# A change to a kernel

A Trainium2 kernel in Tile for eight cores. Each change is traced through the code before it is run; then its result is given, and at the end why.

## The inputs

From the reference program:

~~~python
kernel_name = 'mk_adj_resnorm_d4_adj_r2_b4bfcc'
~~~

The reference program's inputs, by name, type and shape, before any split over the cores:

~~~text
x: bfloat16 [128, 128, 128]
adj: bfloat16 [128, 128]
L0_gnn_Wg0: bfloat16 [128, 128]
L0_gnn_bg0: bfloat16 [128]
L0_gnn_Wg1: bfloat16 [128, 128]
L0_gnn_bg1: bfloat16 [128]
L0_gnn_Wih: bfloat16 [4, 512, 128]
L0_gnn_Whh: bfloat16 [4, 512, 128]
L0_gnn_bih: bfloat16 [4, 512]
L0_gnn_bhh: bfloat16 [4, 512]
L1_gnn_W: bfloat16 [128, 384]
L2_gnn_W1: bfloat16 [256, 128]
L2_gnn_b1: bfloat16 [256]
L2_gnn_g1: bfloat16 [256]
L2_gnn_be1: bfloat16 [256]
L2_gnn_W2: bfloat16 [128, 256]
L2_gnn_b2: bfloat16 [128]
L2_gnn_g2: bfloat16 [128]
L2_gnn_be2: bfloat16 [128]
L3_gnn_W: bfloat16 [3, 128, 128]
L3_gnn_bias: bfloat16 [128]
~~~

## The kernel

This version passes the check below. Lines that stand in the diff are not repeated here, as marked.

~~~python
from concourse import mybir, bass
from concourse.kernels.custom_comms.mesh import tile_mesh_allgather_device
bf = mybir.dt.bfloat16
f32 = mybir.dt.float32
A = mybir.ActivationFunctionType
O = mybir.AluOpType
X = mybir.AxisListType.X
GROUPS = [list(range(8))]
EPS = 1e-5
NEG = -1e30
def input_shard_spec():
    return {"x": (("core_a", "core_b", "hbm"), None, None)}
def kernel(tc, ins, outs):
    nc = tc.nc
    ins = {k: v[tuple(slice(None) for _ in v.shape)] for k, v in ins.items()}
    V, S, G, T = nc.vector, nc.scalar, nc.gpsimd, nc.tensor
    with (
# ... lines 18 to 56 stand in the diff
        nc.sync.dma_start(out=w1[:], in_=ins["L2_gnn_W1"].rearrange("(a c) d -> c a d", c=128))
        w2 = cp.tile([128, 256], bf, name="w2")
        nc.sync.dma_start(out=w2[:], in_=ins["L2_gnn_W2"])
        w3 = cp.tile([128, 3, 128], bf, name="w3")
        nc.sync.dma_start(out=w3[:], in_=ins["L3_gnn_W"].rearrange("k f o -> f k o"))
        bnp = cp.tile([6, 128], bf, name="bnp")
        nc.sync.dma_start(out=bnp[0:2, :], in_=ins["L2_gnn_g1"].rearrange("(a c) -> a c", c=128))
        nc.sync.dma_start(out=bnp[2:4, :], in_=ins["L2_gnn_be1"].rearrange("(a c) -> a c", c=128))
        nc.sync.dma_start(out=bnp[4:5, :], in_=ins["L2_gnn_g2"].unsqueeze(0))
        nc.sync.dma_start(out=bnp[5:6, :], in_=ins["L2_gnn_be2"].unsqueeze(0))
        b3 = cp.tile([1, 128], bf, name="b3")
# ... lines 68 to 114 stand in the diff
                V.tensor_scalar(dst, p3[:], 0.0, None, O.max)
# ... lines 116 to 205 stand in the diff
            for b in range(4):
                V.bn_stats(st[:, b, :], src4[:, b, :])
# ... lines 208 to 274 stand in the diff
                        o0 = (bb * 4 + h) * 33
                        T.matmul(po[:, o0 : o0 + 33], pT[h][:, b * 128 : (b + 1) * 128], va[:, b, h, :], start=(bb == 0 and h == 0), stop=(bb == 1 and h == 3))
                pov = po[:, 0:264].rearrange("p (a c) -> p a c", c=33)
                rc = wp.tile([128, 8], f32, name="rc")
# ... lines 279 to 285 stand in the diff
                    O.add,
# ... lines 287 to 333 stand in the diff
        V.memset(ones1[:], 1.0)
        an = cp.tile([128, 128], f32, name="an")
        anT = cp.tile([128, 128], f32, name="anT")
        V.tensor_tensor(an[:], adj[:], ident[:], O.add)
        V.tensor_tensor(anT[:], adjT[:], ident[:], O.add)
        ad = cp.tile([128, 128], f32, name="ad")
        V.tensor_tensor(ad[:], adj[:], ident[:], O.mult)
        dg = cp.tile([128, 4], f32, name="dg")
        V.reduce_sum(dg[:, 0:1], an[:], axis=X)
        V.reduce_sum(dg[:, 1:2], anT[:], axis=X)
        V.reduce_sum(dg[:, 2:3], ad[:], axis=X)
        deg = cp.tile([128, 1], f32, name="deg")
        V.tensor_tensor(deg[:], dg[:, 0:1], dg[:, 1:2], O.add)
        deg2 = cp.tile([128, 1], f32, name="deg2")
        V.tensor_tensor(deg2[:], deg[:], dg[:, 2:3], O.subtract)
        V.tensor_scalar(deg2[:], deg2[:], -1.0, None, O.add)
        dinv = cp.tile([128, 1], f32, name="dinv")
# ... lines 351 to 363 stand in the diff
        T.transpose(pw[:, 384:512], w2[:, 128:256], ident[:])
# ... lines 365 to 371 stand in the diff
        V.tensor_tensor(a3[:, 0, :], adjT[:], ident[:], O.mult)
        G.affine_select(out=a3[:, 1, :], in_=adjT[:], compare_op=O.is_gt, fill=0.0, base=0, pattern=[[-1, 128]], channel_multiplier=1)
# ... lines 374 to 391 stand in the diff
                V.bn_aggr(mv[:, k, :], stats[:, k, :, :].rearrange("p a b -> p (a b)"))
            snd = cp.tile([128, nh, 2], f32, name="snd" + tag)
            V.tensor_copy(snd[:, :, 0], mv[:, :, 0])
            V.tensor_tensor(snd[:, :, 1], mv[:, :, 0], mv[:, :, 0], O.mult)
            V.tensor_tensor(snd[:, :, 1], snd[:, :, 1], mv[:, :, 1], O.add)
            rcv = cp.tile([128, 8, nh * 2], f32, name="rcv" + tag)
            tile_mesh_allgather_device(
                tc, rcv[:], snd[:].rearrange("p a b -> p (a b)"), "R p f -> S p R f", replica_groups=GROUPS
            )
            sm = cp.tile([128, nh, 2], f32, name="sm" + tag)
            V.tensor_reduce(sm[:].rearrange("p a b -> p (a b)"), rcv[:].rearrange("p r f -> p f r"), X, O.add)
            V.tensor_scalar(sm[:], sm[:], 0.125, None, O.mult)
            ve = cp.tile([128, nh], f32, name="bve" + tag)
            V.tensor_tensor(ve[:], sm[:, :, 0], sm[:, :, 0], O.mult)
            V.tensor_tensor(ve[:], sm[:, :, 1], ve[:], O.subtract)
            V.tensor_scalar(ve[:], ve[:], 0.0, EPS, O.max, O.add)
            rs = cp.tile([128, nh], f32, name="brs" + tag)
            G.tensor_tensor(rs[:], ve[:], nhalf[:, 0:nh], O.pow)
            return mv, sm, rs
        mv1, sm1, rs1 = combine(st1, 2, "1")
        sc1 = cp.tile([128, 2], f32, name="sc1")
        V.tensor_tensor(sc1[:], rs1[:], bnc[:, 0:2], O.mult)
        bi1 = cp.tile([128, 2], f32, name="bi1")
        V.tensor_tensor(bi1[:], sm1[:, :, 0], sc1[:], O.mult)
        V.tensor_tensor(bi1[:], bnc[:, 2:4], bi1[:], O.subtract)
        nb1 = cp.tile([128, 2], f32, name="nb1")
        V.tensor_scalar(nb1[:], bi1[:], -1.0, None, O.mult)
        st2 = cp.tile([128, 1, 4, 6], f32, name="st2")
        oT = cp.tile([128, 16, 128], bf, name="oT")
        pos = []
# ... lines 422 to 428 stand in the diff
                    S.activation(hq[:], pz[:], A.Relu, bias=bi1[:, 0:1], scale=sc1[:, 0:1])
# ... lines 430 to 436 stand in the diff
            V.bn_stats(st2[:, 0, q, :], pos[q])
        mv2, sm2, rs2 = combine(st2, 1, "2")
        nlm = cp.tile([128, 1], f32, name="nlm")
        V.tensor_scalar(nlm[:], mv2[:, 0, 0:1], -1.0, None, O.mult)
        for q in range(4):
            S.activation(oT[:, 4 * q : 4 * q + 4, :].rearrange("p a b -> p (a b)"), pos[q], A.Identity, bias=nlm[:])
        sc2 = cp.tile([128, 1], f32, name="sc2")
        V.tensor_tensor(sc2[:], rs2[:], bnc[:, 4:5], O.mult)
        bi2 = cp.tile([128, 1], f32, name="bi2")
        V.tensor_tensor(bi2[:], sm2[:, :, 0], mv2[:, 0, 0:1], O.subtract)
        V.tensor_tensor(bi2[:], bi2[:], sc2[:], O.mult)
        V.tensor_tensor(bi2[:], bnc[:, 5:6], bi2[:], O.subtract)
        d2 = cp.tile([128, 128], bf, name="d2")
        V.tensor_scalar(d2[:], cen[:], sc2[:], None, O.mult)
        b2 = cp.tile([128, 128], bf, name="b2")
        V.tensor_copy(b2[:], bi2[:].to_broadcast([128, 128]))
        outb = cp.tile([128, 16, 128], bf, name="outb")
        every = cp.tile([128, 4, 8, 512], bf, name="every")
        for q in range(4):
            qs = slice(4 * q, 4 * q + 4)
            py = misc()
            T.matmul(py[:], ident[:], x2[:, qs, :].rearrange("p a b -> p (a b)"), start=True, stop=False)
            T.matmul(py[:], b2[:], cen4[:].rearrange("p a b -> p (a b)"), start=False, stop=False)
            for b in range(4):
                T.matmul(py[:, b * 128 : (b + 1) * 128], oT[:, 4 * q + b, :], d2[:], start=False, stop=(b == 3))
            py4 = py[:].rearrange("p (a b) -> p a b", b=128)
            mv, rstd = ln_stats(py4, "3")
            x3 = wp.tile([128, 4, 128], bf, name="x3")
            V.tensor_tensor(x3[:], py4, rstd[:].unsqueeze(2).to_broadcast([128, 4, 128]), O.mult)
            yk = wp.tile([128, 4, 3, 128], bf, name="yk")
            for bp in range(2):
                for bb in range(2):
                    pk = misc()
                    T.matmul(pk[:, 0:384], x3[:, bp * 2 + bb, :], a3[:].rearrange("p a b -> p (a b)"), start=True, stop=True)
                    eng = S.copy if bb == 0 else V.tensor_copy
                    eng(yk[:, 2 * bp + bb, :, :].rearrange("p k i -> p (k i)"), pk[:, 0:384])
            po = misc()
            T.matmul(po[:], ident[:], x3[:].rearrange("p a b -> p (a b)"), start=True, stop=False)
            T.matmul(po[:], ones1[:], b34[:].rearrange("p a b -> p (a b)"), start=False, stop=False)
            for b in range(4):
                for k in range(3):
                    T.matmul(po[:, b * 128 : (b + 1) * 128], yk[:, b, k, :], w3[:, k, :], start=False, stop=(b == 3 and k == 2))
            po4 = po[:].rearrange("p (a b) -> p a b", b=128)
            mv, rstd = ln_stats(po4, "4")
            nms = wp.tile([128, 4], f32, name="nms")
            V.tensor_tensor(nms[:], mv[:, :, 0], rstd[:], O.mult)
            V.tensor_scalar(nms[:], nms[:], -1.0, None, O.mult)
            for b in range(4):
                if b % 2 == 0:
                    S.activation(outb[:, 4 * q + b, :], po4[:, b, :], A.Identity, bias=nms[:, b : b + 1], scale=rstd[:, b : b + 1])
                else:
                    V.tensor_scalar(outb[:, 4 * q + b, :], po4[:, b, :], mv[:, b, 0:1], rstd[:, b : b + 1], O.subtract, O.mult)
            tile_mesh_allgather_device(
                tc, every[:, q, :, :], outb[:, qs, :].rearrange("p a b -> p (a b)"), "R p f -> S p R f", replica_groups=GROUPS
            )
            for r in range(8):
                (nc.sync, nc.scalar)[r % 2].dma_start(
                    out=outs[0][r * 16 + 4 * q : r * 16 + 4 * q + 4, :, :].rearrange("b t d -> t b d"),
                    in_=every[:, q, r, :].rearrange("p (a b) -> p a b", b=128),
                )
~~~

## The check

Each version is built for the chip and then run in the instruction-level simulator with its race detector on. The run must end, and the outputs must be finite and agree with the reference within bounds. A version can fail by a data race, a semaphore race, a deadlock, NaN or inf, wrong values, a read of memory that it has not written, or a refusal by the build. The simulator fills memory that was never written with NaN and refuses most reads of bytes that still belong to an earlier tile. Tile gives a tile its slot at its first write; tiles of one tag take their slots in the order in which the code first writes them, while other ready work may be reordered; a deadlock over slots is found when the kernel is built.

## Change 1, to the kernel above

~~~diff
--- before.py
+++ after.py
@@ -18,39 +18,48 @@
         tc.sbuf_pool(name="const", bufs=1) as cp,
         tc.sbuf_pool(name="work", bufs=2) as wp,
         tc.sbuf_pool(name="lp", bufs=1) as lp,
-        tc.sbuf_pool(name="w4", bufs=4) as w4,
-        tc.psum_pool(name="pm", bufs=8) as pm,
+        tc.psum_pool(name="pg", bufs=4) as pgp,
+        tc.psum_pool(name="pl", bufs=1) as plp,
     ):
+        def pgt(dt=f32, n=512):
+            return pgp.tile([128, n], dt, name="pg", tag="pg")
+        def plt(k, dt=f32, n=512):
+            return plp.tile([128, n], dt, name=f"pl{k}", tag=f"pl{k}")
+        turn = [0]
+        def pla(dt=f32, n=512):
+            turn[0] += 1
+            return plt(turn[0] % 4, dt, n)
         def misc(dt=f32, n=512):
-            return pm.tile([128, n], dt, name="misc", tag="misc")
+            turn[0] += 1
+            return pgt(dt, n) if turn[0] % 2 else plt(turn[0] // 2 % 4, dt, n)
         adj = cp.tile([128, 128], bf, name="adj")
         nc.sync.dma_start(out=adj[:], in_=ins["adj"])
         x = cp.tile([128, 16, 128], bf, name="x")
-        def load_x(q):
-            nc.sync.dma_start(
+        def load_x(eng, q):
+            eng.dma_start(
                 out=x[:, 4 * q : 4 * q + 4, :], in_=ins["x"][4 * q : 4 * q + 4].rearrange("b t d -> t b d")
             )
-        load_x(0)
+        load_x(nc.sync, 0)
         wg = cp.tile([128, 2, 128], bf, name="wg")
         bg = cp.tile([1, 2, 128], bf, name="bg")
         nc.scalar.dma_start(out=wg[:, 0, :], in_=ins["L0_gnn_Wg0"])
         nc.scalar.dma_start(out=bg[:, 0, :], in_=ins["L0_gnn_bg0"].unsqueeze(0))
-        nc.scalar.dma_start(out=bg[:, 1, :], in_=ins["L0_gnn_bg1"].unsqueeze(0))
-        nc.scalar.dma_start(out=wg[:, 1, :], in_=ins["L0_gnn_Wg1"])
         wih_d = ins["L0_gnn_Wih"].rearrange("p r h -> (p r) h")
         whh_d = ins["L0_gnn_Whh"].rearrange("p r h -> (p r) h")
+        nc.scalar.dma_start(out=wg[:, 1, :], in_=ins["L0_gnn_Wg1"])
+        nc.scalar.dma_start(out=bg[:, 1, :], in_=ins["L0_gnn_bg1"].unsqueeze(0))
         wi1 = cp.tile([128, 4, 128], bf, name="wi1")
-        nc.scalar.dma_start(out=wi1[:], in_=wih_d[0:512, :].rearrange("(g u) h -> u g h", u=128))
-        bl = cp.tile([16, 2, 128], bf, name="bl")
-        nc.scalar.dma_start(out=bl[:, 0, :], in_=ins["L0_gnn_bih"].rearrange("p (g u) -> (p g) u", u=128))
-        nc.scalar.dma_start(out=bl[:, 1, :], in_=ins["L0_gnn_bhh"].rearrange("p (g u) -> (p g) u", u=128))
-        load_x(1)
+        nc.sync.dma_start(out=wi1[:], in_=wih_d[0:512, :].rearrange("(u k) h -> u k h", k=4))
+        bl = cp.tile([8, 4, 128], bf, name="bl")
+        nc.scalar.dma_start(out=bl[0:4, :, :], in_=ins["L0_gnn_bih"].rearrange("p (g u) -> g p u", u=128))
+        nc.scalar.dma_start(out=bl[4:8, :, :], in_=ins["L0_gnn_bhh"].rearrange("p (g u) -> g p u", u=128))
+        load_x(nc.sync, 1)
         wih = cp.tile([128, 12, 128], bf, name="wih")
         whh = cp.tile([128, 12, 128], bf, name="whh")
-        load_x(2)
         nc.sync.dma_start(out=wih[:], in_=wih_d[512:2048, :].rearrange("(u k) h -> u k h", k=12))
-        load_x(3)
+        load_x(nc.sync, 2)
         nc.sync.dma_start(out=whh[:], in_=whh_d[512:2048, :].rearrange("(u k) h -> u k h", k=12))
+        load_x(nc.sync, 3)
         wqkv = cp.tile([128, 384], bf, name="wqkv")
         nc.sync.dma_start(out=wqkv[:], in_=ins["L1_gnn_W"])
         w1 = cp.tile([128, 2, 128], bf, name="w1")
@@ -68,47 +77,50 @@
         nc.sync.dma_start(out=b3[:], in_=ins["L3_gnn_bias"].unsqueeze(0))
         S.preload_act_table(A.Exp)
         ident = cp.tile([128, 128], bf, name="ident")
-        V.memset(ident[:], 0.0)
+        G.memset(ident[:], 0.0)
         G.affine_select(out=ident[:], in_=ident[:], compare_op=O.not_equal, fill=1.0, base=0, pattern=[[-1, 128]], channel_multiplier=1)
         onec = cp.tile([128, 1], bf, name="onec")
         V.memset(onec[:], 1.0)
         nhalf = cp.tile([128, 16], f32, name="nhalf")
         V.memset(nhalf[:], -0.5)
+        ind = cp.tile([8, 4, 512], bf, name="ind")
+        V.memset(ind[:], 0.0)
+        for base in (1, 5, -3):
+            G.affine_select(out=ind[:], in_=ind[:], compare_op=O.not_equal, fill=1.0, base=base, pattern=[[1, 4], [0, 512]], channel_multiplier=-1)
+        SLOT = {1: 0, 2: 1, 3: 2, 0: 3}
+        GATE = [1, 2, 3, 0]
         adjT = cp.tile([128, 128], bf, name="adjT")
-        pt = misc(bf, 1024)
+        pt = pgt(bf, 1024)
         T.transpose(pt[:, 0:128], adj[:], ident[:])
         V.tensor_copy(adjT[:], pt[:, 0:128])
         rs4 = cp.tile([1, 4, 128], bf, name="rs4")
-        pr = misc()
+        pr = pgt()
         T.matmul(pr[0:1, 0:128], onec[:], adjT[:], start=True, stop=True)
         V.tensor_copy(rs4[:], pr[0:1, 0:128].unsqueeze(1).to_broadcast([1, 4, 128]))
         bg4 = cp.tile([1, 4, 128], bf, name="bg4")
         V.tensor_copy(bg4[:], bg[:, 0, :].unsqueeze(1).to_broadcast([1, 4, 128]))
-        hT = [cp.tile([128, 8, 128], bf, name=f"hT{k}") for k in range(2)]
+        hT = [cp.tile([128, 4, 128], bf, name=f"hT{k}") for k in range(4)]
         def gcn(q):
-            p0 = misc()
+            p0 = pgt()
             for b in range(4):
                 T.matmul(p0[:, b * 128 : (b + 1) * 128], x[:, 4 * q + b, :], adjT[:], start=(b == 0), stop=(b == 3))
             a0 = wp.tile([128, 512], bf, name="a0")
             V.tensor_copy(a0[:], p0[:])
-            p1 = misc()
+            p1 = pgt()
             T.matmul(p1[:], rs4[:, 0, :], bg4[:].rearrange("p a b -> p (a b)"), start=True, stop=False)
             for b in range(4):
                 T.matmul(p1[:, b * 128 : (b + 1) * 128], a0[:, b * 128 : (b + 1) * 128], wg[:, 0, :], start=False, stop=(b == 3))
             h1 = wp.tile([128, 512], bf, name="h1")
-            if q < 2:
-                S.activation(h1[:], p1[:], A.Relu)
-            else:
-                V.tensor_scalar(h1[:], p1[:], 0.0, None, O.max)
-            p2 = misc()
+            S.activation(h1[:], p1[:], A.Relu)
+            p2 = pgt()
             for b in range(4):
                 T.matmul(p2[:, b * 128 : (b + 1) * 128], h1[:, b * 128 : (b + 1) * 128], adjT[:], start=(b == 0), stop=(b == 3))
             a1 = wp.tile([128, 512], bf, name="a1")
             V.tensor_copy(a1[:], p2[:])
-            p3 = misc()
+            p3 = pgt()
             T.matmul(p3[:], bg[:, 1, :], rs4[:].rearrange("p a b -> p (a b)"), start=True, stop=False)
             T.matmul(p3[:], wg[:, 1, :], a1[:], start=False, stop=True)
-            dst = hT[q // 2][:, 4 * (q % 2) : 4 * (q % 2) + 4, :].rearrange("p a b -> p (a b)")
+            dst = hT[q][:].rearrange("p a b -> p (a b)")
             if q < 2:
                 S.activation(dst, p3[:], A.Relu)
             else:
@@ -116,90 +128,100 @@
         wi1T = cp.tile([128, 4, 128], bf, name="wi1T")
         wihT = cp.tile([128, 12, 128], bf, name="wihT")
         whhT = cp.tile([128, 12, 128], bf, name="whhT")
-        bias = cp.tile([128, 16], f32, name="bias")
         def prep1():
-            p = misc(bf, 1024)
-            for g in range(4):
-                T.transpose(p[:, g * 128 : (g + 1) * 128], wi1[:, g, :], ident[:])
-            S.copy(wi1T[:].rearrange("p a b -> p (a b)"), p[:, 0:512])
-            pb = misc()
-            T.matmul(pb[:, 0:16], bl[:, 0, :], ident[0:16, 0:16], start=True, stop=False)
-            T.matmul(pb[:, 0:16], bl[:, 1, :], ident[0:16, 0:16], start=False, stop=True)
-            for g in range(4):
-                V.tensor_scalar(bias[:, g::4], pb[:, g:16:4], 1.0 if g == 2 else 0.5, None, O.mult)
+            V.tensor_scalar(blg[:], bl[:], gsc[:], None, O.mult)
+            p = pgt(bf, 1024)
+            for k in range(4):
+                T.transpose(p[:, k * 128 : (k + 1) * 128], wi1[:, k, :], ident[:])
+            S.copy(wi1T[:].rearrange("p a b -> p (a b)").rearrange("p (u k) -> p k u", k=4), p[:, 0:512].rearrange("p (a b) -> p a b", b=128))
+            V.tensor_scalar(wi1T[:, 2, :], wi1T[:, 2, :], 2.0, None, O.mult)
+        blg = cp.tile([8, 4, 128], bf, name="blg")
+        gsc = cp.tile([8, 1], f32, name="gsc")
+        V.memset(gsc[:], 1.0)
+        for base in (-2, -6):
+            G.affine_select(out=gsc[:], in_=gsc[:], compare_op=O.not_equal, fill=2.0, base=base, pattern=[[0, 1]], channel_multiplier=1)
         def prep2():
             for dst, src in ((wihT, wih), (whhT, whh)):
                 dv = dst[:].rearrange("p a b -> p (a b)").rearrange("p (u k) -> p k u", k=12)
                 for k0 in (0, 8):
                     n = min(8, 12 - k0)
-                    p = misc(bf, 1024)
+                    p = pgt(bf, 1024)
                     for j in range(n):
                         T.transpose(p[:, j * 128 : (j + 1) * 128], src[:, k0 + j, :], ident[:])
                     S.copy(dv[:, k0 : k0 + n, :], p[:, : n * 128].rearrange("p (a b) -> p a b", b=128))
-        def act_gate(out, ps, g, p):
-            S.activation(out, ps, A.Tanh, bias=bias[:, (p - 1) * 4 + g : (p - 1) * 4 + g + 1], scale=1.0 if g == 2 else 0.5)
-        def half_plus(eng, t):
-            eng.tensor_scalar(t, t, 0.5, 0.5, O.mult, O.add)
+                V.tensor_scalar(dst[:, 2::4, :], dst[:, 2::4, :], 2.0, None, O.mult)
         def ltile(n, name):
-            pool = wp if name[0:2] in ("c_", "hs") else lp
-            return pool.tile([128, n], bf, name=name, tag=name)
-        def lstm1(q):
-            hh = hT[q // 2][:, 4 * (q % 2) : 4 * (q % 2) + 4, :].rearrange("p a b -> p (a b)")
-            sfx = f"_{q % 2 + 2 * (q // 2)}"
-            gt = {}
-            for g in (0, 2, 3):
-                ps = misc()
-                T.matmul(ps[:], wi1T[:, g, :], hh, start=True, stop=True)
-                gt[g] = ltile(512, f"p{g}" + sfx)
-                act_gate(gt[g][:], ps[:], g, 1)
-            half_plus(V, gt[0][:])
-            half_plus(G, gt[3][:])
-            c = ltile(512, "pc" + sfx)
-            V.tensor_tensor(c[:], gt[0][:], gt[2][:], O.mult)
-            tcn = ltile(512, "pt" + sfx)
-            S.activation(tcn[:], c[:], A.Tanh)
-            V.tensor_tensor(hh, gt[3][:], tcn[:], O.mult)
-        def lstm(hf):
-            for p in range(2, 5):
-                nw = 128 // p
-                n = 8 * nw
-                cc = hs = None
-                for s in range(p):
-                    xin = hT[hf][:, :, s : s + p * (nw - 1) + 1 : p]
-                    order = [0, 2] + ([1] if s else []) + [3]
-                    gt = ltile(4 * 512, f"g_{hf}")
-                    slot = {0: 0, 1: 1, 3: 2, 2: 3}
-                    gv = {g: gt[:, slot[g] * n : slot[g] * n + n] for g in range(4)}
-                    ps = None
-                    per = 512 // n
-                    for j, g in enumerate(order):
-                        if j % per == 0:
-                            ps = misc()
-                        o = ps[:, (j % per) * n : (j % per) * n + n]
-                        kk = (p - 2) * 4 + g
-                        T.matmul(o.rearrange("p (a b) -> p a b", b=nw), wihT[:, kk, :], xin, start=(j % per == 0), stop=(s == 0), skip_group_check=True)
-                        if s:
-                            T.matmul(o, whhT[:, kk, :], hs[:, :n], start=False, stop=True, skip_group_check=True)
-                        act_gate(gv[g], o, g, p)
-                    half_plus(V, gt[:, 0 : (2 * n if s else n)])
-                    half_plus(G, gv[3])
-                    c = ltile(512, f"c_{hf}")
-                    if s == 0:
-                        V.tensor_tensor(c[:, :n], gv[0], gv[2], O.mult)
-                    else:
-                        ig = ltile(512, f"ig_{hf}")
-                        V.tensor_tensor(ig[:, :n], gv[0], gv[2], O.mult)
-                        fc = ltile(512, f"fc_{hf}")
-                        V.tensor_tensor(fc[:, :n], gv[1], cc[:, :n], O.mult)
-                        V.tensor_tensor(c[:, :n], fc[:, :n], ig[:, :n], O.add)
-                    cc = c
-                    tcn = ltile(512, f"tc_{hf}")
-                    S.activation(tcn[:, :n], c[:, :n], A.Tanh)
-                    if s < p - 1:
-                        hs = ltile(512, f"hs_{hf}")
-                        V.tensor_tensor(hs[:, :n], gv[3], tcn[:, :n], O.mult)
-                    else:
-                        V.tensor_tensor(xin, gv[3].rearrange("p (a b) -> p a b", b=nw), tcn[:, :n].rearrange("p (a b) -> p a b", b=nw), O.mult)
+            return lp.tile([128, n], bf, name=name, tag=name)
+        def gates(q, p, s, xin, hs, n, gt, ps, slots):
+            k0, m = slots[0], len(slots)
+            lo = ps[:, : m * n]
+            shape = lambda a: a.rearrange("p (a b) -> p a b", b=n // 4)
+            T.matmul(lo.rearrange("p (m n) -> p m n", n=n), blg[:, p - 1, :], ind[:, k0 : k0 + m, :n], start=True, stop=False, skip_group_check=True)
+            for j, sl in enumerate(slots):
+                o = ps[:, j * n : j * n + n]
+                kk = (p - 2) * 4 + GATE[sl]
+                w = wi1T[:, GATE[sl], :] if p == 1 else wihT[:, kk, :]
+                T.matmul(shape(o), w, xin, start=False, stop=(s == 0), skip_group_check=True)
+            if s:
+                for j, sl in enumerate(slots):
+                    T.matmul(ps[:, j * n : j * n + n], whhT[:, (p - 2) * 4 + GATE[sl], :], hs, start=False, stop=True, skip_group_check=True)
+            S.activation(gt[:, k0 * n : (k0 + m) * n], lo, A.Tanh, scale=0.5)
+        def lstm(q, p):
+            nw = 128 // p
+            n = 4 * nw
+            C = hs = None
+            for s in range(p):
+                xin = hT[q][:, :, s : s + p * (nw - 1) + 1 : p]
+                gt = ltile(2048, f"gt{q}")
+                order = list(range(0 if s else 1, 4))
+                per = 512 // n
+                for j in range(0, len(order), per):
+                    gates(q, p, s, xin, hs, n, gt, plt(q) if j == 0 else pgt(), order[j : j + per])
+                gv = [gt[:, k * n : k * n + n] for k in range(4)]
+                G.tensor_scalar(gv[2], gv[2], 0.5, 0.5, O.mult, O.add)
+                Cn = wp.tile([128, 512], bf, name=f"C{q}", tag=f"C{q}")[:, :n]
+                if s == 0:
+                    V.scalar_tensor_tensor(Cn, gv[3], 1.0, gv[1], O.add, O.mult)
+                else:
+                    u = ltile(256, f"u{q}")[:, :n]
+                    w = ltile(256, f"w{q}")[:, :n]
+                    V.scalar_tensor_tensor(u, gv[0], 1.0, C, O.add, O.mult)
+                    V.scalar_tensor_tensor(w, gv[3], 1.0, gv[1], O.add, O.mult)
+                    V.scalar_tensor_tensor(Cn, u, 0.5, w, O.mult, O.add)
+                C = Cn
+                tcn = ltile(512, f"tc{q}")[:, :n]
+                S.activation(tcn, C, A.Tanh, scale=0.5)
+                if s < p - 1:
+                    hs = wp.tile([128, 256], bf, name=f"hs{q}", tag=f"hs{q}")[:, :n]
+                    V.tensor_tensor(hs, gv[2], tcn, O.mult)
+                else:
+                    V.tensor_tensor(xin, gv[2].rearrange("p (a b) -> p a b", b=nw), tcn.rearrange("p (a b) -> p a b", b=nw), O.mult)
+        cen = cp.tile([128, 128], bf, name="cen")
+        xm = cp.tile([128, 16], f32, name="xm")
+        xc = cp.tile([128, 16, 128], bf, name="xc")
+        mask4 = cp.tile([128, 4, 128], bf, name="mask4")
+        maskT4 = cp.tile([128, 4, 128], bf, name="maskT4")
+        sel = cp.tile([128, 4, 128], bf, name="sel")
+        nm = [cp.tile([128, 128], bf, name=f"nm{k}") for k in range(2)]
+        vaug = [cp.tile([128, 4, 4, 33], bf, name=f"vaug{k}") for k in range(4)]
+        def prep_attn():
+            V.tensor_scalar(cen[:], ident[:], -1.0 / 128, None, O.add)
+            for m, a, nme in ((mask4, adj, "mk0"), (maskT4, adjT, "mk1")):
+                mk = cp.tile([128, 128], bf, name=nme)
+                V.tensor_scalar(mk[:], a[:], 0.0, NEG, O.is_equal, O.mult)
+                V.tensor_copy(m[:], mk[:].unsqueeze(1).to_broadcast([128, 4, 128]))
+            G.memset(sel[:], 0.0)
+            for h in range(4):
+                G.affine_select(out=sel[:], in_=sel[:], compare_op=O.not_equal, fill=1.0, base=-32 * h, pattern=[[-1, 4], [0, 128]], channel_multiplier=1)
+            for k in range(2):
+                G.memset(nm[k][:], 0.0)
+            for k in range(4):
+                G.memset(vaug[k][:], 1.0)
+        def center(q):
+            ks = slice(4 * q, 4 * q + 4)
+            V.tensor_reduce(xm[:, ks], x[:, ks, :], X, O.add)
+            G.tensor_scalar(xm[:, ks], xm[:, ks], -1.0 / 128, None, O.mult)
+            G.tensor_tensor(xc[:, ks, :], x[:, ks, :], xm[:, ks].unsqueeze(2).to_broadcast([128, 4, 128]), O.add)
         def ln_stats(src4, name):
             st = wp.tile([128, 4, 6], f32, name="st", tag="st" + name)
             mv = wp.tile([128, 4, 2], f32, name="mv", tag="mv" + name)
@@ -208,67 +230,76 @@
             for b in range(4):
                 V.bn_aggr(mv[:, b, :], st[:, b, :])
             ve = wp.tile([128, 4], f32, name="ve", tag="ve" + name)
-            V.tensor_scalar(ve[:], mv[:, :, 1], EPS, None, O.add)
+            G.tensor_scalar(ve[:], mv[:, :, 1], EPS, None, O.add)
             rstd = wp.tile([128, 4], f32, name="rstd", tag="rstd" + name)
             G.tensor_tensor(rstd[:], ve[:], nhalf[:, 0:4], O.pow)
             return mv, rstd
         x2 = cp.tile([128, 16, 128], bf, name="x2")
+        aT = cp.tile([128, 16, 128], bf, name="aT")
+        st1 = cp.tile([128, 2, 4, 6], f32, name="st1")
         def attn(q):
+            P = pla if q == 2 else pgt
             qs = slice(4 * q, 4 * q + 4)
-            py = misc()
+            py = P()
             T.matmul(py[:], ident[:], xc[:, qs, :].rearrange("p a b -> p (a b)"), start=True, stop=False)
             for b in range(4):
-                T.matmul(py[:, b * 128 : (b + 1) * 128], hT[q // 2][:, 4 * (q % 2) + b, :], cen[:], start=False, stop=(b == 3))
+                T.matmul(py[:, b * 128 : (b + 1) * 128], hT[q][:, b, :], cen[:], start=False, stop=(b == 3))
             py4 = py[:].rearrange("p (a b) -> p a b", b=128)
             mv, rstd = ln_stats(py4, "1")
-            x1 = wp.tile([128, 4, 128], bf, name="x1")
+            x1 = wp.tile([128, 4, 128], bf, name="x1", tag=f"x1_{q}")
             V.tensor_tensor(x1[:], py4, rstd[:].unsqueeze(2).to_broadcast([128, 4, 128]), O.mult)
-            px = misc(bf, 1024)
+            yield
+            px = P(bf, 1024)
             for b in range(4):
                 T.transpose(px[:, b * 128 : (b + 1) * 128], x1[:, b, :], ident[:])
             x1T = wp.tile([128, 512], bf, name="x1T")
             V.tensor_copy(x1T[:], px[:, 0:512])
             qk = []
             for j in range(2):
-                pq = misc()
+                pq = P()
                 T.matmul(pq[:], wqkv[:, j * 128 : (j + 1) * 128], x1T[:], start=True, stop=True)
                 qt = wp.tile([128, 512], bf, name="qk", tag=f"qk{j}")
                 S.copy(qt[:], pq[:])
                 qk.append(qt)
-            pv = misc()
+            pv = P()
             for b in range(4):
                 T.matmul(pv[:, b * 128 : (b + 1) * 128], x1T[:, b * 128 : (b + 1) * 128], wqkv[:, 256:384], start=(b == 0), stop=(b == 3))
-            va = vaug[q % 2]
+            va = vaug[q]
             S.copy(va[:].rearrange("p a b c -> p (a b) c")[:, :, 0:32], pv[:].rearrange("p (a c) -> p a c", c=32))
-            nm = wp.tile([128, 16], bf, name="nm")
-            for h in range(4):
-                r = slice(32 * h, 32 * h + 32)
-                ps = misc()
+            yield
+            def scores(m4, l, r, more):
+                ps = [P() for _ in range(4)]
+                for h in range(4):
+                    T.matmul(ps[h][:], ident[:], m4[:].rearrange("p a b -> p (a b)"), start=True, stop=False, skip_group_check=True)
                 for b in range(4):
                     bs = slice(b * 128, (b + 1) * 128)
-                    T.matmul(ps[:, bs], qk[0][r, bs], qk[1][r, bs], start=(b == 0), stop=False)
-                T.matmul(ps[:], ident[:], mask4[:].rearrange("p a b -> p (a b)"), start=False, stop=True)
-                V.tensor_reduce(nm[:, 4 * h : 4 * h + 4], ps[:].rearrange("p (b j) -> p b j", j=128), X, O.max, negate=True)
-            pn = misc(bf, 1024)
-            T.transpose(pn[0:16, 0:128], nm[:], ident[:])
-            nt = nmT[q % 2]
-            V.tensor_copy(nt[0:16, :], pn[0:16, 0:128])
+                    for h in range(4):
+                        hr = slice(32 * h, 32 * h + 32)
+                        T.matmul(ps[h][:, bs], l[hr, bs], r[hr, bs], start=False, stop=not more, skip_group_check=True)
+                return ps
+            nmq = nm[q % 2]
+            for h, ps in enumerate(scores(mask4, qk[0], qk[1], False)):
+                V.tensor_reduce(nmq[:, 32 * h : 32 * h + 4], ps[:].rearrange("p (b j) -> p b j", j=128), X, O.max, negate=True)
+            yield
+            pn = P(bf, 1024)
+            T.transpose(pn[:, 0:128], nmq[:], ident[:])
+            nt = wp.tile([128, 128], bf, name="nt")
+            V.tensor_copy(nt[:], pn[:, 0:128])
+            ps = scores(maskT4, qk[1], qk[0], True)
+            for b in range(4):
+                bs = slice(b * 128, (b + 1) * 128)
+                for h in range(4):
+                    hr = slice(32 * h, 32 * h + 32)
+                    T.matmul(ps[h][:, bs], sel[hr, b, :], nt[hr, :], start=False, stop=True, skip_group_check=True)
             pT = []
             for h in range(4):
-                r = slice(32 * h, 32 * h + 32)
-                ps = misc()
-                for b in range(4):
-                    bs = slice(b * 128, (b + 1) * 128)
-                    T.matmul(ps[:, bs], qk[1][r, bs], qk[0][r, bs], start=(b == 0), stop=False)
-                T.matmul(ps[:], ident[:], maskT4[:].rearrange("p a b -> p (a b)"), start=False, stop=False)
-                for b in range(4):
-                    T.matmul(ps[:, b * 128 : (b + 1) * 128], sel[:, h * 4 + b, :], nt[:], start=False, stop=(b == 3))
                 t = wp.tile([128, 512], bf, name="pT", tag=f"pT{h}")
-                S.activation(t[:], ps[:], A.Exp, scale=32.0**-0.5)
+                S.activation(t[:], ps[h][:], A.Exp, scale=32.0**-0.5)
                 pT.append(t)
+            yield
             y2 = wp.tile([128, 4, 128], bf, name="y2")
             for bp in range(2):
-                po = misc()
+                po = P()
                 for bb in range(2):
                     b = bp * 2 + bb
                     for h in range(4):
@@ -279,7 +310,7 @@
                 V.reciprocal(rc[:], pov[:, :, 32])
                 at = wp.tile([128, 8, 32], bf, name="at")
                 V.tensor_tensor(at[:], pov[:, :, 0:32], rc[:].unsqueeze(2).to_broadcast([128, 8, 32]), O.mult)
-                V.tensor_tensor(
+                (V if q == 3 else G).tensor_tensor(
                     y2[:, 2 * bp : 2 * bp + 2, :].rearrange("p a b -> p (a b)"),
                     at[:].rearrange("p a b -> p (a b)"),
                     x1[:, 2 * bp : 2 * bp + 2, :].rearrange("p a b -> p (a b)"),
@@ -287,47 +318,34 @@
                 )
             mv, rstd = ln_stats(y2[:], "2")
             for b in range(4):
-                V.tensor_scalar(x2[:, 4 * q + b, :], y2[:, b, :], mv[:, b, 0:1], rstd[:, b : b + 1], O.subtract, O.mult)
+                (G if q < 3 and b < 2 else V).tensor_scalar(x2[:, 4 * q + b, :], y2[:, b, :], mv[:, b, 0:1], rstd[:, b : b + 1], O.subtract, O.mult)
+            yield
+            pg = P()
+            for b in range(4):
+                T.matmul(pg[:, b * 128 : (b + 1) * 128], x2[:, 4 * q + b, :], ahT[:], start=(b == 0), stop=(b == 3))
+            aq = aT[:, 4 * q : 4 * q + 4, :].rearrange("p a b -> p (a b)")
+            S.copy(aq, pg[:])
+            for hf in range(2):
+                pz = P()
+                T.matmul(pz[:], w1T[:, hf * 128 : (hf + 1) * 128], aq, start=True, stop=True)
+                V.bn_stats(st1[:, hf, q, :], pz[:])
+            yield
         gcn(0)
         prep1()
-        lstm1(0)
+        lstm(0, 1)
         gcn(1)
-        lstm1(1)
+        lstm(1, 1)
         prep2()
-        lstm(0)
-        cen = cp.tile([128, 128], bf, name="cen")
-        V.tensor_scalar(cen[:], ident[:], -1.0 / 128, None, O.add)
-        xs = cp.tile([128, 16], f32, name="xs")
-        xm = cp.tile([128, 16], f32, name="xm")
-        xc = cp.tile([128, 16, 128], bf, name="xc")
-        for k in range(2):
-            ks = slice(8 * k, 8 * k + 8)
-            V.tensor_reduce(xs[:, ks], x[:, ks, :], X, O.add)
-            V.tensor_scalar(xm[:, ks], xs[:, ks], -1.0 / 128, None, O.mult)
-            G.tensor_tensor(xc[:, ks, :], x[:, ks, :], xm[:, ks].unsqueeze(2).to_broadcast([128, 8, 128]), O.add)
-        mask4 = cp.tile([128, 4, 128], bf, name="mask4")
-        maskT4 = cp.tile([128, 4, 128], bf, name="maskT4")
-        for m, a, nme in ((mask4, adj, "mk0"), (maskT4, adjT, "mk1")):
-            mk = cp.tile([128, 128], bf, name=nme)
-            V.tensor_scalar(mk[:], a[:], 0.0, NEG, O.is_equal, O.mult)
-            V.tensor_copy(m[:], mk[:].unsqueeze(1).to_broadcast([128, 4, 128]))
-        sel = cp.tile([128, 16, 128], bf, name="sel")
-        G.memset(sel[:], 0.0)
-        G.affine_select(out=sel[:], in_=sel[:], compare_op=O.not_equal, fill=1.0, base=0, pattern=[[-1, 16], [0, 128]], channel_multiplier=1)
-        nmT = [cp.tile([128, 128], bf, name=f"nmT{k}") for k in range(2)]
-        vaug = [cp.tile([128, 4, 4, 33], bf, name=f"vaug{k}") for k in range(2)]
-        for k in range(2):
-            G.memset(nmT[k][:], 0.0)
-            G.memset(vaug[k][:], 1.0)
-        attn(0)
-        attn(1)
         gcn(2)
-        lstm1(2)
+        lstm(2, 1)
         gcn(3)
-        lstm1(3)
-        lstm(1)
-        attn(2)
-        attn(3)
+        lstm(3, 1)
+        for q in range(4):
+            for p in (2, 3, 4):
+                lstm(q, p)
+        prep_attn()
+        for q in range(4):
+            center(q)
         cen4 = cp.tile([128, 4, 128], bf, name="cen4")
         V.tensor_copy(cen4[:], cen[:].unsqueeze(1).to_broadcast([128, 4, 128]))
         ones1 = cp.tile([1, 128], bf, name="ones1")
@@ -351,13 +369,13 @@
         G.tensor_tensor(dinv[:], deg2[:], nhalf[:, 0:1], O.pow)
         t1 = cp.tile([128, 128], bf, name="t1")
         V.tensor_scalar(t1[:], an[:], dinv[:], None, O.mult)
-        pa = misc(bf, 1024)
+        pa = pgt(bf, 1024)
         T.transpose(pa[:, 0:128], t1[:], ident[:])
         ahT = cp.tile([128, 128], bf, name="ahT")
         V.tensor_scalar(ahT[:], pa[:, 0:128], dinv[:], None, O.mult)
         w1T = cp.tile([128, 256], bf, name="w1T")
         w2T = cp.tile([128, 2, 128], bf, name="w2T")
-        pw = misc(bf, 1024)
+        pw = pgt(bf, 1024)
         T.transpose(pw[:, 0:128], w1[:, 0, :], ident[:])
         T.transpose(pw[:, 128:256], w1[:, 1, :], ident[:])
         T.transpose(pw[:, 256:384], w2[:, 0:128], ident[:])
@@ -365,7 +383,7 @@
         V.tensor_copy(w1T[:], pw[:, 0:256])
         V.tensor_copy(w2T[:].rearrange("p a b -> p (a b)"), pw[:, 256:512])
         bnc = cp.tile([128, 6], f32, name="bnc")
-        pn = misc(bf, 1024)
+        pn = pgt(bf, 1024)
         T.transpose(pn[:, 0:6], bnp[:], ident[0:6, 0:6])
         V.tensor_copy(bnc[:], pn[:, 0:6])
         a3 = cp.tile([128, 3, 128], bf, name="a3")
@@ -374,18 +392,11 @@
         G.affine_select(out=a3[:, 2, :], in_=adjT[:], compare_op=O.is_gt, fill=0.0, base=0, pattern=[[1, 128]], channel_multiplier=-1)
         b34 = cp.tile([1, 4, 128], bf, name="b34")
         V.tensor_copy(b34[:], b3[:].unsqueeze(1).to_broadcast([1, 4, 128]))
-        aT = cp.tile([128, 16, 128], bf, name="aT")
-        st1 = cp.tile([128, 2, 4, 6], f32, name="st1")
-        for q in range(4):
-            pg = misc()
-            for b in range(4):
-                T.matmul(pg[:, b * 128 : (b + 1) * 128], x2[:, 4 * q + b, :], ahT[:], start=(b == 0), stop=(b == 3))
-            aq = aT[:, 4 * q : 4 * q + 4, :].rearrange("p a b -> p (a b)")
-            S.copy(aq, pg[:])
-            for hf in range(2):
-                pz = misc()
-                T.matmul(pz[:], w1T[:, hf * 128 : (hf + 1) * 128], aq, start=True, stop=True)
-                V.bn_stats(st1[:, hf, q, :], pz[:])
+        run = [attn(q) for q in range(4)]
+        for t in range(9):
+            for q in range(4):
+                if 0 <= t - q < 6:
+                    next(run[q])
         def combine(stats, nh, tag):
             mv = cp.tile([128, nh, 2], f32, name="bmv" + tag)
             for k in range(nh):
@@ -422,7 +433,7 @@
         for q in range(4):
             hb = []
             for hf in range(2):
-                pz = misc()
+                pz = pgt()
                 T.matmul(pz[:], w1T[:, hf * 128 : (hf + 1) * 128], aT[:, 4 * q : 4 * q + 4, :].rearrange("p a b -> p (a b)"), start=True, stop=True)
                 hq = wp.tile([128, 512], bf, name="hq", tag=f"hq{hf}")
                 if hf == 0:
@@ -430,7 +441,7 @@
                 else:
                     V.tensor_scalar(hq[:], pz[:], sc1[:, 1:2], nb1[:, 1:2], O.mult, O.max)
                 hb.append(hq)
-            po = misc()
+            po = plt(q)
             pos.append(po[:])
             for hf in range(2):
                 T.matmul(pos[q], w2T[:, hf, :], hb[hf][:], start=(hf == 0), stop=(hf == 1))
~~~

### Trace

1. The hunks, in order.
- Pools: `w4` and the eight-slot `pm` go. `pg` (four slots of one tag) and `pl` (tags `pl0`..`pl3`, one slot each) come, with `pgt`, `plt`, `pla` and a new `misc`.
- Loads: `wi1` becomes `(u k) h -> u k h`; `bl` becomes `[8,4,128]`; queues are reordered.
- Constants: `ident` is cleared by G; `ind`, `GATE` are new; `hT` becomes four tiles.
- gcn: `pgt`, and Relu on S always for `h1`.
- prep and LSTM: `blg`, `gsc`, doubled g weights, bias through a matmul, one `lstm(q, p)`.
- Attention: `center`, `prep_attn`, a generator with yields, `sel`/`nm`/`nt` in a new layout, some work on G, and the `aT`/`st1` stage moved inside.
- Driver: LSTMs first, constants, then nine pipelined ticks. The tail uses `pgt` and `plt(q)`.

2. PSUM space. `pgt` of 512 f32 or 1024 bf16 is 2048 bytes, one bank. Four `pg` plus four `pl` make 8 banks, the whole 16 KiB per partition. It fits exactly.

3. LSTM1 weights. Row 4u+k of `wih_d[0:512]` sits at partition u, block k. After the transposes, `"p (u k) -> p k u"` with k=4 puts column u of block k at flat 4u+k, the original row. So `wi1T[:, g, :]` is gate g. The other weights keep k=12, with kk=(p-2)*4+gate. `wi1T[:, 2, :]` and `dst[:, 2::4, :]` (2, 6, 10) double the g gate. Both doublings follow the S.copy that writes those bytes.

4. Does the bias indicator pick the right rows? The select fills 1 where base - partition + slot = 0. Base 1: slots 0..3 get partitions 1,2,3,4. Base 5: slots 0..2 get 5,6,7; slot 3 would need 8, which does not exist. Base -3: slot 3 gets 0. Hence slot 0 has {1,5}, slot 1 {2,6}, slot 2 {3,7}, slot 3 {0,4}. With `bl` row g for bih and 4+g for bhh, this is `GATE = [1, 2, 3, 0]`. `gsc` is 2 at partitions 2 and 6, the g rows. `gsc` and `blg` are Python names assigned before `prep1()` is called, and the memset and selects of `gsc` precede that call. Closed.

5. `gates`, by hand. p=1: n=512, per=1, order [1,2,3], three groups in `pl{q}`, `pg`, `pg`. p=2: n=256, per=2; s=0 gives [1,2],[3], s=1 gives [0,1],[2,3]. p=3: nw=42, n=168, per=3, 504 columns at most. p=4: n=128, per=4, 512 columns. No output passes a bank. The bias matmul with `start=True` covers all m*n columns; the gate matmuls use `start=False`. The Trainium skill's PSUM page says `first_mm` clears the bank's bits, sets those of the columns written, and later matmuls add where bits are set. TensorE matmuls complete in program order, so the sum is bias + W x + W h. Operand shapes: `blg[:, p-1, :]` is [8,128], `ind` slice [8,m,n], both from partition 0. `shape(o)` is [128,4,nw], as is `xin`.

6. Is `gt` read where unwritten? At s=0, slots 1..3 are written; only `gv[1..3]` are read. `gv[0]` is read only when s>0, where order starts at 0. `u`, `w` and `hs` have 256 columns, needed only for p≥2, n≤256. Closed.

7. LSTM arithmetic. tanh(0.5z) is 2σ-1; for g, 0.5·2z gives tanh(z). s=0: C=(t_i+1)g=2ig. Later: u=(t_f+1)C=4fc, w=2ig, C=0.5u+w=2(fc+ig). `tanh(0.5C)` is tanh(c). `gv[2]` becomes σ(o) before its use. The carried C is read before `Cn` is written, and its tag has two slots. The last step writes only `xin`'s own positions, as the removed code did.

8. Generator length. Yields come after x1, after `va`, after the first max, after `pT`, after x2, and after `bn_stats`: six. `0 <= t - q < 6` with t to 8 gives each q exactly six calls; q=3 runs t=3..8. All four finish `st1` before `combine`.

9. Slots across yields. `x1` has a tag per q. `qk0/1` have two slots: q=0 writes at t=1, q=1 at t=2, q=2 at t=3. At t=3 the loop runs q=0's last read (stage 3) before q=2's write. For q=3 at t=4, q=1's stage 3 comes earlier in the same tick. `pT`: q=0 writes at t=3 and reads at t=4, before q=1 writes there. `nm[q%2]`: q=0 is read at t=3, q=2 writes at t=4. No cycle.

10. Can `scores` starve for banks? It holds four tiles at once; `pg` has four, and no PSUM tile crosses a yield: `py`, `px`, `pq`, `pv`, `pn`, `po`, `pg`, `pz` are all consumed inside their stage. For q=2, four consecutive turns modulo 4 are four distinct `pl` tags. Every earlier tile's reader is already in the code ahead of it. Closed.

11. Row tiles in one bank. Bank h receives the full-array mask, then only `hr` of the same h, both for qk and for `sel[hr, b, :]`, `nt[hr, :]`. The PSUM page's collision is between different row tiles in one bank; here the four row tiles go to four banks. The full-height mask versus a 32-row tile is not the case measured there, and all these writes are in one TensorE queue.

12. New max layout. `nmq[:, 32h+b]` is transposed to row 32h+b of `nt`. `sel` has 1 where partition = 32h+b at index b, so `sel[hr, b, :]` contracted with `nt[hr, :]` broadcasts exactly that row over the 128 key rows. Unused columns of `nm` are zeroed in `prep_attn`. Operands `qk[1], qk[0]` with `maskT4` give the transposed scores. Putting the mask before the scores changes only rounding on masked entries.

13. G's new work: `y2`, x2 halves, `ve`, `xm`, `vaug` memsets. All operands are SBUF; PSUM sources stay on V, S. Columns 0:32 of `vaug[q]` are overwritten by S, column 32 keeps 1. `xm` is f32, so the reduction's result is kept in f32.

14. Names used in `attn`: `ahT`, `w1T`, `cen`, `xc`, `sel` are all assigned and written before `run` is built. The tail: `pos[q]` occupies `pl{q}` until `oT`'s activation; `hq` inputs use `pg`. The final loop's `misc` alternates and may wait on `pl`, whose readers precede it.

15. SBUF total. Constants come to about 106 kB (`every` is 32768), `work` about 59 kB, `lp` 4·(4096+1024+1024)=24576. That is about 190 kB per partition, against roughly 208 KiB usable by the SBUF page; the margin exceeds 5 KiB.

16. Weighing. No fault is found. The riskiest new access is the multi-bank score group held across four row tiles within a four-slot pool; it closes because no `P()` tile outlives its stage and `ps = [P() for _ in range(4)]` needs exactly four slots. The forecast is a pass, the residue being checks on the interleaved groups, which carry `skip_group_check=True`.

Verdict before the run: it passes the check (chance of passing: 86 in 100).

### Result

The version passed the check.

## Why change 1 passed

A near version deadlocked:

~~~text
concourse.bass_interp.DeadlockException: Deadlock detected!
Tile pl3_2071 (needed by I-2072, InstMatmult from kernel.py::437) is waiting for a slot of tag 'pl3' (without tag= or offset=, a tile's tag is its name) of pool 'pl' (bufs=1); all of that tag's slots are held by pl3_2039.
If the tiles on a line above must be live at the same time, raise bufs= for their tag or give some of them another tag.
Core 0, ins I-2074, InstTensorScalarPtr from kernel.py::442 deadlocked waiting for instruction I-2072, InstMatmult from kernel.py::437 to complete in instruction I-2074
[cut]
~~~

From that version to this one:

~~~diff
--- before.py
+++ after.py
@@ -434,5 +434,5 @@
             hb = []
             for hf in range(2):
-                pz = misc()
+                pz = pgt()
                 T.matmul(pz[:], w1T[:, hf * 128 : (hf + 1) * 128], aT[:, 4 * q : 4 * q + 4, :].rearrange("p a b -> p (a b)"), start=True, stop=True)
                 hq = wp.tile([128, 512], bf, name="hq", tag=f"hq{hf}")
@@ -442,5 +442,5 @@
                     V.tensor_scalar(hq[:], pz[:], sc1[:, 1:2], nb1[:, 1:2], O.mult, O.max)
                 hb.append(hq)
-            po = misc()
+            po = plt(q)
             pos.append(po[:])
             for hf in range(2):
~~~

The easiest place to break is the BN stage, where `pos.append(po[:])` keeps four PSUM accumulators live from their matmuls, through `combine(st2, 1, "2")`, to the `A.Identity` activation that reads `pos[q]`. Each `pl` tag has one slot. `po = plt(q)` gives the four long-lived tiles four distinct tags, and `pz = pgt()` keeps the eight short-lived `pz` tiles in `pg`, where each is freed once `hq` is made.

The near version drew all twelve tiles from `misc()`, which alternates `pgt` with `plt(turn[0] // 2 % 4)`. In call order pz, pz, po, the twelve calls give six `pl` tiles over four tags, so two tags are drawn twice. The 19 `pla` calls of `attn(2)` have already advanced `turn`, so the six tags run pl2, pl3, pl0, pl1, pl2, pl3: the second is the `po` of q=0 and the sixth is the second `pz` of q=3. The message shows the result: `pl3_2071` waits for the single slot held by `pl3_2039`. The holder is that `po` of q=0. Its last reader, the activation after `combine`, needs statistics from all four q, so the slot cannot come free first. The waiter is that `pz` of q=3: counted from the hunk headers, line 437 is the matmul into `pz` and line 442 is the `V.tensor_scalar(hq[:], pz[:], ...)` that waits for it. The rule comes from the message: tiles live at the same time need more slots or other tags.

The trace in hindsight. The forecast was right. Step 14 touched the deciding place in one sentence: `pos[q]` occupies `pl{q}` and "`hq` inputs use `pg`". It did not count the tiles or say that `combine` holds all four at once, and step 16 ranked the score group as riskiest instead.

Step 10 is right that "no PSUM tile crosses a yield": every tile that `attn` takes from `P()`, `py` and the lists `ps` included, is read before the next yield, so the closing reason in step 16 stands. Step 13 is false in one item: the `vaug` memsets are not new work for G, since the removed code already had `G.memset(vaug[k][:], 1.0)`; only their number grew from two to four.

The SBUF total in step 15 is given without its items, but a recount of the printed tiles comes to about the same, and step 11 leaves the full-height mask against a 32-row tile open. The pass settles space for this build; it settles nothing about that pairing on a chip (not run).

To carry over. When a shared PSUM pool is split into single-slot tags, list the tiles that stay live across a loop or a global reduction, and check that each has its own tag and that no short-lived tile is rotated onto that tag while the long-lived tile is live.
